# A change to a kernel

A Trainium2 kernel in Tile. Each change is traced through the code before it is run; then its result is given, and at the end why.

## The inputs

From the reference program:

~~~python
kernel_name = 'mk_decoder_preln_d1_seqx_r2_07b9dd'
~~~

The reference program's inputs, by name, type and shape:

~~~text
x: float32 [2, 2048, 512]
ctx_1024: float32 [2, 154, 512]
L0_attn_w_qkv: float32 [512, 1536]
L0_attn_proj_matrix: float32 [16, 32, 128]
L0_attn_w_out: float32 [512, 512]
L0_attn_b_out: float32 [512]
L0_xattn_Wq: float32 [512, 512]
L0_xattn_bq: float32 [512]
L0_xattn_Wk: float32 [512, 512]
L0_xattn_bk: float32 [512]
L0_xattn_Wv: float32 [512, 512]
L0_xattn_bv: float32 [512]
L0_xattn_Wo: float32 [512, 512]
L0_xattn_bo: float32 [512]
L0_ffn_router_w: float32 [512, 8]
L0_ffn_w_gate: float32 [8, 512, 256]
L0_ffn_w_up: float32 [8, 512, 256]
L0_ffn_w_down: float32 [8, 256, 512]
L0_ffn_ws_gate: float32 [512, 512]
L0_ffn_ws_up: float32 [512, 512]
L0_ffn_ws_down: float32 [512, 512]
~~~

## The kernel

This version passes the check below. Parts that the changes do not touch are left out, as marked.

~~~python
import math
from contextlib import ExitStack
import concourse.bass as bass
import concourse.tile as tile
from concourse import mybir
from concourse.masks import make_identity
from concourse._compat import with_exitstack
F32 = mybir.dt.float32
FR = mybir.dt.float32r
AF = mybir.ActivationFunctionType
ALU = mybir.AluOpType
AX = mybir.AxisListType
PSUM = bass.MemoryType.PSUM
DRAM = bass.MemoryType.DRAM
P = 128
D = 512
NC = D // P
H = 16
HD = 32
FEAT = 128
TB = 512
NT = TB // P
E = 8
TOPK = 6
F = 256
NF = F // P
LN_EPS = 1e-5
Z_EPS = 1e-8
LAG = 3
SC = 4
GROUP = 2
@with_exitstack
def decoder_layer(
    ctx: ExitStack,
    tc: tile.TileContext,
    x: bass.AP,
    ctx_t: bass.AP,
    w_qkv: bass.AP,
    proj: bass.AP,
    w_out: bass.AP,
    b_out: bass.AP,
    wq_t: bass.AP,
    wk_t: bass.AP,
    wv_t: bass.AP,
    wo_t: bass.AP,
    bq: bass.AP,
    bk: bass.AP,
    bv: bass.AP,
    bo: bass.AP,
    router_w: bass.AP,
    w_gate: bass.AP,
    w_up: bass.AP,
# ... lines 53 to 58 left out
):
    nc = tc.nc
    tokens = x.shape[0]
    nblk = tokens // TB
    bpb = nblk // batches
    keys = ctx_t.shape[1] // batches
    const = ctx.enter_context(tc.tile_pool(name="const", bufs=1))
    big = ctx.enter_context(tc.tile_pool(name="big", bufs=17))
    work = ctx.enter_context(tc.tile_pool(name="work", bufs=4))
    small = ctx.enter_context(tc.tile_pool(name="small", bufs=4))
    ps = ctx.enter_context(tc.tile_pool(name="ps", bufs=8 - SC, space=PSUM))
    sc = ctx.enter_context(tc.tile_pool(name="sc", bufs=SC, space=PSUM))
    dram = ctx.enter_context(tc.tile_pool(name="dram", bufs=1, space=DRAM))
    summed_up = ctx.enter_context(ExitStack())
    rows = ctx.enter_context(ExitStack())
    rowp = rows.enter_context(tc.tile_pool(name="rowp", bufs=1, side="right"))
    kvp = summed_up.enter_context(tc.tile_pool(name="kvp", bufs=4, side="right"))
    attending = ctx.enter_context(ExitStack())
    early = attending.enter_context(tc.tile_pool(name="early", bufs=5))
    ident = const.tile([P, P], F32, name="ident")
    make_identity(nc, ident)
    power = const.tile([P, 1], F32, name="power")
    nc.gpsimd.memset(power, -0.5)
    ones = const.tile([P, HD], F32, name="ones")
    nc.gpsimd.memset(ones, 1.0)
    def chunked(w):
        return w.rearrange("(c p) n -> p c n", p=P)
    def bank(name):
        return ps.tile([P, 512], F32, tag="ps", name=name)
    def eight(shape, dtype, name):
        return big.tile(shape, dtype, tag="b8", name=name)
    def half(name, dtype=F32):
        return work.tile([P, 512], dtype, tag="kp", name=name, bufs=9)
    def pair_of(name, n=TB):
        return work.tile([P, 2, n], FR, tag="hl", name=name, bufs=4)
    def tile_of(d, b, t):
        at = b * TB + t * P
        return d[at : at + P, :]
    def load_row(d, name):
        row = rowp.tile([P, D], F32, tag="row", name=name)
        nc.sync.dma_start(out=row, in_=d.to_broadcast([P, D]))
        return row
    def low(dst, src, hi, eng=None):
        (eng or nc.vector).tensor_tensor(dst, src, hi.bitcast(F32), ALU.subtract)
    def load_weight(w, name):
        raw = eight([P, NC, w.shape[1]], F32, f"raw_{name}")
        for k in range(NC):
            nc.sync.dma_start(out=raw[:, k], in_=w[k * P : (k + 1) * P, :])
        return [raw[:, k] for k in range(NC)]
    def split_weight(raw, name, busy=False):
        hi = eight([P, NC, D], FR, f"{name}_hi")
        lo = eight([P, NC, D], FR, f"{name}_lo")
        for k in range(NC):
            if isinstance(raw, list):
# ... lines 113 to 115 left out
            if busy:
                nc.gpsimd.tensor_scalar(hi[:, k], part, 1.0, None, ALU.mult)
            else:
                nc.scalar.copy(hi[:, k], part)
            low(lo[:, k], part, hi[:, k], nc.gpsimd if busy or k % 2 else nc.vector)
        return hi, lo
    TERMS = ((0, 0), (1, 0), (0, 1))
    def product(dst, pairs):
        todo = [(a[i], b[j]) for a, b in pairs for i, j in TERMS]
        for n, (a, b) in enumerate(todo):
            nc.tensor.matmul(dst, lhsT=a, rhs=b, start=n == 0, stop=n == len(todo) - 1)
            yield
    def project(dst, w, col, src):
        return product(
            dst,
            [
                (
                    (w[0][:, k, col : col + P], w[1][:, k, col : col + P]),
                    (src[0][:, k, :], src[1][:, k, :]),
                )
                for k in range(NC)
            ],
        )
    def times(dst, src, t, w):
        rows = slice(t * P, (t + 1) * P)
        return product(
            dst,
            [
                ((src[0][:, k, rows], src[1][:, k, rows]), (w[0][:, k, :], w[1][:, k, :]))
                for k in range(w[0].shape[1])
            ],
        )
    class Dense:
        def __init__(self):
            self.waiting = []
            self.timed = []
        def add(self, *parts):
            self.waiting += parts
        def after(self, n, do):
            self.timed.append([n, do])
        def tick(self):
            for timer in self.timed:
                timer[0] -= 1
            due = [t for t in self.timed if t[0] <= 0]
            self.timed = [t for t in self.timed if t[0] > 0]
            for _, do in due:
                do()
        def fill(self, n=None):
            while (self.waiting or self.timed) and (n is None or n > 0):
                if self.waiting:
                    try:
                        next(self.waiting[0])
                    except StopIteration:
                        self.waiting.pop(0)
                        continue
                self.tick()
                n = n and n - 1
        def run(self):
            while self.waiting:
                self.fill(1)
        def until(self, made, key):
            while key not in made:
                self.fill(1)
    dense = Dense()
    class Columns:
        first = True
        def batch(self):
            self.first = True
        def matmul(self, *args, **kw):
            ins = nc.tensor.matmul(*args, **kw)
            tc.keep_in_program_order(ins)
    columns = Columns()
    def fl(k, f):
        return int((k + 1) * f + 1e-6) - int(k * f + 1e-6)
    def normalize(xs, name, xn=None, pinned=False):
        xn = xs if xn is None else xn
        st = small.tile([P, 6], F32, tag="st", name=f"st_{name}")
        mv = small.tile([P, 2], F32, tag="mv", name=f"mv_{name}")
        sd = small.tile([P, 1], F32, tag="sd", name=f"sd_{name}")
        rs = small.tile([P, 1], F32, tag="rs", name=f"rs_{name}")
# ... lines 196 to 204 left out
    def transposed(xn, xt, t, name):
        pt = ps.tile([P, NC, P], F32, tag="ps", name=f"pt_{name}")
        for c in range(NC):
            nc.tensor.transpose(pt[:, c, :], xn[:, c * P : (c + 1) * P], ident)
        rows = slice(t * P, (t + 1) * P)
        nc.scalar.copy(xt[0][:, :, rows], pt)
        low(xt[1][:, :, rows], pt, xt[0][:, :, rows])
    def layernorm(d, b, at, xts, name):
        made = {}
        def values(t):
            if t == 0:
                xts[b] = new_xt(f"{name}{b}")
            made[t] = normalize(load_tile(d, at, t, f"{name}{b}_"), f"{name}{b}_{t}")
            yield from ()
        def turn(t):
            transposed(made.pop(t), xts[b], t, f"{name}{b}_{t}")
            yield
            yield
        return [values(t) for t in range(NT)], [turn(t) for t in range(NT)]
    def new_xt(name):
        return [eight([P, NC, TB], FR, f"{n}_{name}") for n in ("xh", "xl")]
    def load_tile(d, b, t, name):
        xs = work.tile([P, D], F32, tag="xs", name=f"xs{name}{b}_{t}", bufs=5)
        nc.sync.dma_start(out=xs, in_=tile_of(d, b, t))
        return xs
    def stack(dst, d, parts=(0, 1, 0)):
        for r, part in enumerate(parts):
            nc.sync.dma_start(
                out=dst[r * HD : (r + 1) * HD].bitcast(F32),
                in_=d[part].rearrange("(h d) n -> d h n", d=HD),
            )
    def store_pair(d, hl):
        nc.sync.dma_start(out=d.rearrange("r p n -> p r n"), in_=hl.bitcast(F32))
    open_early = [True]
    def out_tile(name, src, dst, row, parts, w):
        if open_early:
            xs = early.tile([P, D], F32, tag="eq", name=f"xr_{name}")
        else:
            xs = work.tile([P, D], F32, tag="xs", name=f"xr_{name}", bufs=5)
        nc.sync.dma_start(out=xs, in_=src)
        nc.gpsimd.tensor_tensor(xs, xs, row, ALU.add)
        po = bank(f"po_{name}")
        yield from product(po, [(part, (w[0][:, c, :], w[1][:, c, :])) for c, part in enumerate(parts)])
        nc.vector.tensor_tensor(xs, xs, po, ALU.add)
        dense.after(8, lambda: nc.sync.dma_start(out=dst, in_=xs))
    x1 = [dram.tile([TB, D], F32, name=f"x1_{b}") for b in range(nblk)]
    x2 = [dram.tile([TB, D], F32, name=f"x2_{b}") for b in range(nblk)]
# ... lines 252 to 259 left out
    raw = wk
    wk = [eight([P, NC, D], FR, f"wk_{i}") for i in ("hi", "lo")]
    for t in range(NT):
        pt = ps.tile([P, NC, P], F32, tag="ps", name=f"pt_a0_{t}")
        for c in range(NC):
            nc.tensor.transpose(pt[:, c, :], xs[t][:, c * P : (c + 1) * P], ident)
        hi, lo = (h[:, :, t * P : (t + 1) * P] for h in xts[0])
        a = nc.scalar.copy(hi, pt)
        b = nc.vector.tensor_tensor(lo, pt, hi.bitcast(F32), ALU.subtract)
        c = nc.scalar.copy(wk[0][:, t], raw[t])
        d = (nc.gpsimd if t % 2 else nc.vector).tensor_tensor(wk[1][:, t], raw[t], wk[0][:, t].bitcast(F32), ALU.subtract)
    praw = eight([3 * HD, H * FEAT], F32, "praw")
    for r in range(3):
        nc.sync.dma_start(out=praw[r * HD : (r + 1) * HD], in_=proj)
    wv = split_weight(wv, "wv")
    pst = eight([3 * HD, H * FEAT], FR, "pst")
    nc.vector.tensor_copy(pst, praw)
    rest = slice(2 * HD, 3 * HD)
    low(pst[rest], praw[rest], pst[rest])
    wq = split_weight(load_weight(w_qkv[:, :D], "wq"), "wq")
    prows = []
    def load_rows():
        raw = half("prow").rearrange("p (c f) -> p c f", c=NC)
        for h in range(4):
            nc.sync.dma_start(
                out=raw[h * HD : (h + 1) * HD],
                in_=proj.rearrange("d (c h f) -> d h c f", c=NC, h=4)[:, h],
            )
        pair = eight([P, 2, NC, FEAT], FR, "prows")
        nc.scalar.copy(pair[:, 0], raw)
        low(pair[:, 1], raw, pair[:, 0], nc.gpsimd)
        prows.append(pair)
    kvs, kszs, pkvs, kaccs, made_kv = [], [], [], [], []
    qd = [[dram.tile([2, P, TB], F32, name=f"qd{b}_{c}") for c in range(NC)] for b in range(nblk)]
    stks, vas, kps = {}, {}, {}
    def to_heads(hl, d, src):
        nc.scalar.copy(hl[:, 0], src)
        low(hl[:, 1], src, hl[:, 0])
        store_pair(d, hl)
    def features(src, name, e=None):
        e = half(f"e_{name}") if e is None else e
        nc.scalar.activation(e, src, AF.Relu, scale=-1.0)
        nc.scalar.activation(e, e, AF.Exp, scale=-1.0)
        nc.vector.scalar_tensor_tensor(e, src, 0.0, e, ALU.max, ALU.add)
        return e
    def key_chunk(b, c):
        pk = bank(f"pk{b}_{c}")
        yield from project(pk, wk, c * P, xts[b])
        kd = dram.tile([2, P, TB], F32, tag=f"kd{c}", name=f"kd{b}_{c}", bufs=2)
        to_heads(pair_of(f"khl{b}_{c}"), kd, pk)
        def read():
            stks[b, c] = eight([3 * HD, 4, TB], FR, f"kst{b}_{c}")
            stack(stks[b, c], kd)
        dense.after(8, read)
    def value_tile(b, t):
        if t == 0:
            vas[b] = eight([P, NT, D], F32, f"va{b}")
        pv = bank(f"pv{b}_{t}")
        yield from times(pv, xts[b], t, wv)
        nc.scalar.copy(vas[b][:, t], pv)
    def query_chunk(b, c):
        pq = bank(f"pq{b}_{c}")
        yield from project(pq, wq, c * P, xts[b])
        to_heads(pair_of(f"qhl{b}_{c}"), qd[b][c], pq)
    def key_features(b, c, t):
        if (b % bpb, c, t) == (0, 0, 0):
            bt = b // bpb
            kaccs.append(eight([P, H * FEAT], F32, f"kacc{bt}"))
            nc.gpsimd.memset(kaccs[bt], 0.0)
        rows = slice(t * P, (t + 1) * P)
        pp = sc.tile([P, 4, FEAT], F32, tag="sc", name=f"pp{b}_{c}_{t}")
        for h in range(4):
            head = slice((4 * c + h) * FEAT, (4 * c + h + 1) * FEAT)
            nc.tensor.matmul(
                pp[:, h], lhsT=stks[b, c][:, h, rows], rhs=pst[:, head], start=True, stop=True
            )
        kp = features(pp.rearrange("p h f -> p (h f)"), f"k{b}_{c}_{t}")
        acc = kaccs[b // bpb][:, c * 512 : (c + 1) * 512]
        nc.gpsimd.tensor_tensor(acc, acc, kp, ALU.add)
        kps[b, c, t] = kp
    def key_values(b, c, t):
        bt = b // bpb
        if len(pkvs) == bt:
            pkvs.append(ps.tile([P, NC, FEAT], F32, tag="ps", name=f"pkv{bt}"))
            made_kv.append(0)
        kp = kps.pop((b, c, t))
        for h in range(4):
            col = (4 * c + h) * HD
            columns.matmul(
# ... lines 349 to 352 left out
                stop=b % bpb == bpb - 1 and t == NT - 1,
                skip_group_check=True,
            )
        made_kv[bt] += 1
        if made_kv[bt] == bpb * NC * NT:
            summary(bt)
    def summary(bt):
        kvt = work.tile([P, NC, FEAT], F32, tag="kp", name=f"kvt{bt}", bufs=9)
        nc.vector.tensor_copy(kvt, pkvs[bt])
        pt = ps.tile([P, NC, P], F32, tag="ps", name=f"ptkv{bt}")
        for c in range(NC):
            nc.tensor.transpose(pt[:, c, :], kvt[:, c, :], ident)
        kvs.append(kvp.tile([P, H, HD], F32, tag="kv", name=f"kv{bt}"))
        nc.vector.tensor_copy(
            kvs[bt].rearrange("p h d -> p (h d)"), pt.rearrange("p c n -> p (c n)")
        )
        ksz = kvp.tile([P, NC, 4, HD], F32, tag="kv", name=f"ksz{bt}")
        nc.gpsimd.memset(ksz, 0.0)
        kszs.append(ksz)
        pks = bank(f"pks{bt}")
        for c in range(NC):
            nc.tensor.matmul(
                pks[c * HD : (c + 1) * HD, :],
                lhsT=ones,
                rhs=kaccs[bt][:, c * 512 : (c + 1) * 512],
                start=True,
                stop=True,
            )
        ks = half(f"ks{bt}")
        nc.vector.tensor_copy(ks, pks)
        dense.fill(0)
        pt = ps.tile([P, 4, P], F32, tag="ps", name=f"ptks{bt}")
        for h in range(4):
            nc.tensor.transpose(pt[:, h, :], ks[:, h * FEAT : (h + 1) * FEAT], ident)
        for c in range(NC):
            nc.vector.tensor_copy(ksz[:, c, :, c : c + 1], pt[:, :, c * HD : c * HD + 1])
    for b in range(nblk):
        ln, tr = layernorm(x, b + 1, b + 1, xts, "a") if b + 1 < nblk else ([], [])
        dense.add(key_chunk(b, 0), value_tile(b, 0), value_tile(b, 1), key_chunk(b, 1))
        dense.add(value_tile(b, 2), *ln[:1], value_tile(b, 3), *ln[1:2], key_chunk(b, 2), *ln[2:3])
        dense.add(*tr[:1], query_chunk(b, 0), *ln[3:], *tr[1:2], key_chunk(b, 3))
        dense.add(*tr[2:3], query_chunk(b, 1), *tr[3:], query_chunk(b, 2), query_chunk(b, 3))
    qsts, qps, pds, nums, numd, zrs, zds, ats = {}, {}, {}, {}, {}, {}, {}, {}
    def load_pair(b, c):
        two = eight([P, 2, 2, TB], FR, f"qh{b}_{c}")
        for i in range(2):
            qsts[b, c + i] = two[:, i]
            nc.sync.dma_start(
                out=two[:, i].bitcast(F32), in_=qd[b][c + i].rearrange("r p n -> p r n")
            )
    def load_queries(b, c):
        qsts[b, c] = eight([3 * HD, 4, TB], FR, f"qst{b}_{c}")
        stack(qsts[b, c], qd[b][c])
    def query_features(b, c, h):
        head = slice((4 * c + h) * FEAT, (4 * c + h + 1) * FEAT)
        pp = sc.tile([P, TB], F32, tag="sc", name=f"pqp{b}_{c}_{h}")
        nc.tensor.matmul(pp, lhsT=pst[:, head], rhs=qsts[b, c][:, h, :], start=True, stop=True)
        e = None
        if b < bpb and h:
            e = early.tile([P, TB], F32, tag="eq", name=f"eq{b}_{c}_{h}")
        qps[b, c, h] = features(pp, f"q{b}_{c}_{h}", e)
    def chunk_features(b, c):
        pps = [sc.tile([P, TB], F32, tag="sc", name=f"pqp{b}_{c}_{h}") for h in range(4)]
        for n, (i, j) in enumerate(TERMS):
            for h in (3, 2, 1, 0):
                rows = slice(h * HD, (h + 1) * HD)
                columns.matmul(
                    pps[h],
                    lhsT=prows[0][rows, i, c, :],
                    rhs=qsts[b, c][rows, j, :],
                    start=n == 0,
                    stop=n == 2,
                    skip_group_check=True,
                )
        for h in range(4):
            qps[b, c, h] = features(pps[h], f"q{b}_{c}_{h}")
    def numerators(b, c):
        if c == 0:
            if b < bpb:
                numd[b] = dram.tile([P, NC, TB], F32, name=f"numd{b}")
            else:
                nums[b] = eight([P, NC, TB], F32, f"num{b}")
        pn = bank(f"pn{b}_{c}")
        for h in (3, 2, 1, 0):
            columns.matmul(
                pn[h * HD : (h + 1) * HD, :],
                lhsT=kvs[b // bpb][:, 4 * c + h, :],
                rhs=qps[b, c, h],
                start=True,
                stop=True,
            )
        if b < bpb:
            num = half(f"num{b}_{c}")
            nc.vector.tensor_copy(num, pn)
            dense.after(8, lambda: nc.sync.dma_start(out=numd[b][:, c], in_=num))
        else:
            nc.vector.tensor_copy(nums[b][:, c], pn)
    def denominators(b, c):
        if c == 0:
            pds[b] = bank(f"pd{b}")
        for h in range(4):
            columns.matmul(
                pds[b][h * HD : (h + 1) * HD, :],
                lhsT=kszs[b // bpb][:, c, h, :],
                rhs=qps.pop((b, c, h)),
                start=c == 0,
                stop=c == NC - 1,
                skip_group_check=True,
            )
        if c == NC - 1:
            reciprocals(b, pds.pop(b))
    def reciprocals(b, pd):
        den = half(f"den{b}")
        nc.vector.tensor_scalar(den, pd, Z_EPS, None, ALU.add)
        dd = dram.tile([4, NC, TB], F32, name=f"dd{b}")
        for h in range(4):
            nc.sync.dma_start(out=dd[h], in_=den[h * HD : h * HD + NC, :])
        z = small.tile([P, H * TB // P], F32, tag="z", name=f"z{b}", bufs=1)
        flat = "h c n -> (h c n)"
        zd = dram.tile([4, NC, TB], F32, name=f"zd{b}")
        def turned():
            nc.sync.dma_start(out=z, in_=dd.rearrange(flat).rearrange("(p n) -> p n", p=P))
        def stored():
            tc.keep_in_program_order(nc.vector.reciprocal(z, z))
            nc.sync.dma_start(out=zd.rearrange(flat).rearrange("(p n) -> p n", p=P), in_=z)
        dense.after(16 if b < nblk - 1 else 10, turned)
        dense.after(60 if b <= bpb else 24 if b < nblk - 1 else 24, stored)
        zds[b] = zd
    def load_numerators(b):
        nums[b] = eight([P, NC, TB], F32, f"num{b}")
        nc.gpsimd.dma_start(out=nums[b], in_=numd[b])
    def load_reciprocals(b, c):
        two = pair_of(f"zr{b}_{c}").bitcast(F32)
        for h in range(4):
            nc.sync.dma_start(
                out=two[h * HD : (h + 1) * HD],
                in_=zds[b][h : h + 1, c : c + 2].to_broadcast([HD, 2, TB]),
            )
        for i in range(2):
            zrs[b, c + i] = two[:, i]
    def attended(b, c):
        if c == 0:
            ats[b] = [eight([P, NC, TB], FR, f"at{b}_{i}") for i in range(2)]
        at = nums[b][:, c]
        nc.gpsimd.tensor_tensor(at, at, zrs.pop((b, c)), ALU.mult)
        nc.scalar.copy(ats[b][0][:, c], at)
        low(ats[b][1][:, c], at, ats[b][0][:, c])
    def attention_out(b, t):
        if not 0 <= b < nblk:
            return
        rows = slice(t * P, (t + 1) * P)
        hi, lo = ats[b]
        parts = [(hi[:, c, rows], lo[:, c, rows]) for c in range(NC)]
        yield from out_tile(f"a{b}_{t}", tile_of(x, b, t), tile_of(x1[b], 0, t), bout, parts, wout)
    def attention_outs(b):
        return [attention_out(b, t) for t in range(NT)]
    scale = 1.0 / math.sqrt(HD)
    heads_rows = 4 * keys
    nj = -(-heads_rows // P)
    pairs = []
    for h in range(4):
        for j in range(nj):
            first, last = max(h * keys, j * P), min((h + 1) * keys, (j + 1) * P)
            if first < last:
                pairs.append((h, j, first - j * P, last - j * P, first - h * keys))
    order = sorted(range(len(pairs)), key=lambda i: ([p[0] for p in pairs[:i]].count(pairs[i][0]), i))
    nkeys = batches * keys
    bq_sb = const.tile([P, NC], F32, name="bq_sb")
    bk_sb = const.tile([P, NC], F32, name="bk_sb")
    nc.sync.dma_start(out=bq_sb, in_=bq)
    nc.sync.dma_start(out=bk_sb, in_=bk)
    ckd = [dram.tile([2, P, nkeys], F32, name=f"ckd{c}") for c in range(NC)]
    vd = [dram.tile([keys, D], F32, name=f"vd{bt}") for bt in range(batches)]
    ct = []
    def context_load():
        craw = eight([P, NC, nkeys], F32, "craw")
        nc.sync.dma_start(out=craw, in_=chunked(ctx_t))
        for i in range(2):
            ct.append(eight([P, NC, nkeys], FR, f"ct{i}"))
        nc.scalar.copy(ct[0], craw)
        low(ct[1], craw, ct[0], nc.gpsimd)
    def context_key(c, w):
        pk = bank(f"xpk{c}")[:, :nkeys]
        yield from project(pk, w, c * P, ct)
        kf = half(f"kf{c}")[:, :nkeys]
        nc.vector.tensor_scalar(kf, pk, bk_sb[:, c : c + 1], scale, ALU.add, ALU.mult)
        hl = pair_of(f"xkhl{c}", nkeys)
        nc.scalar.copy(hl[:, 0], kf)
        low(hl[:, 1], kf, hl[:, 0])
        store_pair(ckd[c], hl)
    def context_value(bt, first, w, row):
        n = min(P, keys - first)
        at = bt * keys + first
        pv = bank(f"xpv{bt}_{first}")
        yield from product(
            pv[:n, :],
            [
                (
                    (ct[0][:, k, at : at + n], ct[1][:, k, at : at + n]),
                    (w[0][:, k, :], w[1][:, k, :]),
                )
# ... lines 554 to 560 left out
    def load_keys(bt, c):
        ksts[bt, c] = res.tile([3 * HD, 4, keys], FR, tag="keys", name=f"xkst{bt}_{c}", bufs=4)
        for r, part in enumerate((0, 0, 1)):
            nc.gpsimd.dma_start(
                out=ksts[bt, c][r * HD : (r + 1) * HD].bitcast(F32),
                in_=ckd[c][part].rearrange("(h d) n -> d h n", d=HD)[
                    :, :, bt * keys : (bt + 1) * keys
                ],
            )
    def load_values(bt):
        vbd = vbp.tile([P, NC, len(pairs), HD], F32, tag="vbd", name=f"vbd{bt}")
        nc.gpsimd.memset(vbd, 0.0)
        for i, (h, _, r0, r1, key) in enumerate(pairs):
            nc.sync.dma_start(
                out=vbd[r0:r1, :, i, :],
                in_=vd[bt][key : key + r1 - r0].rearrange("k (c h d) -> k c h d", c=NC, h=4)[
                    :, :, h, :
                ],
            )
        vbds[bt] = vbd
    qts, xsts, es, atts, cxs = {}, {}, {}, {}, {}
    def cross_query(b, c):
        if b >= nblk:
            return
        pq = bank(f"xpq{b}_{c}")
        yield from project(pq, xwq, c * P, qts[b])
        hl = pair_of(f"xhl{b}_{c}")
        bias = bq_sb[:, c : c + 1]
        nc.scalar.activation(hl[:, 0], pq, AF.Identity, bias=bias)
# ... lines 590 to 592 left out
        d = dram.tile([2, P, TB], F32, tag=f"xqd{c}", name=f"xqd{b}_{c}", bufs=2)
        store_pair(d, hl)
        def read():
            xsts[b, c] = eight([3 * HD, 4, TB], FR, f"xst{b}_{c}")
            stack(xsts[b, c], d)
        dense.after(18, read)
    def scores(b, c, t):
        name = f"{b}_{c}_{t}"
        bt = b // bpb
        nb = small.tile([P, 4], F32, tag="nb", name=f"nb{name}")
        sm = small.tile([P, 4], F32, tag="sm", name=f"sm{name}")
        e = work.tile([P, 4, keys], F32, tag="kp", name=f"xe{name}", bufs=9)
        for g in range(2):
            two = slice(2 * g, 2 * g + 2)
            psc = sc.tile([P, 2, keys], F32, tag="sc", name=f"psc{name}_{g}")
            for i in range(2):
                h = 2 * g + i
                nc.tensor.matmul(
                    psc[:, i],
                    lhsT=xsts[b, c][:, h, t * P : (t + 1) * P],
                    rhs=ksts[bt, c][:, h, :],
                    start=True,
                    stop=True,
                )
            nc.vector.tensor_reduce(nb[:, two], psc, AX.X, ALU.max, negate=True)
            for i in range(2):
                h = 2 * g + i
# ... lines 620 to 623 left out
        nc.vector.reciprocal(sm, sm)
        nc.gpsimd.tensor_tensor(e, e, sm.unsqueeze(2).to_broadcast([P, 4, keys]), ALU.mult)
        es[b, c, t] = e.rearrange("p h k -> p (h k)")
    def turn(b, c, t):
        whole = nj - 1
        left = heads_rows - whole * P
        if t == 0:
            atts[b, c] = (
                eight([P, whole, TB], F32, f"att{b}_{c}"),
                half(f"rest{b}_{c}"),
                ps.tile([P, NT, P], F32, tag="ps", name=f"tail{b}_{c}"),
            )
        e = es.pop((b, c, t))
        att, rest, tail = atts[b, c]
        pt = ps.tile([P, whole, P], F32, tag="ps", name=f"xpt{b}_{c}_{t}")
        for j in range(whole):
            nc.tensor.transpose(pt[:, j, :], e[:, j * P : (j + 1) * P], ident)
        nc.tensor.transpose(tail[:left, t, :], e[:, whole * P :], ident)
        dst = att[:, :, t * P : (t + 1) * P]
        if t == NT - 1:
            nc.scalar.copy(dst, pt)
            nc.scalar.copy(rest[:left], tail[:left].rearrange("p t n -> p (t n)"))
        else:
            nc.vector.tensor_copy(dst, pt)
    def values(b, c):
        if c == 0:
            cxs[b] = [eight([P, NC, TB], FR, f"cx{b}_{i}") for i in range(2)]
        att, rest, _ = atts.pop((b, c))
        pc = bank(f"pc{b}_{c}")
# ... lines 653 to 668 left out
    def cross_out(b, t):
        if b < 0:
            return
        hi, lo = cxs[b]
        rows = slice(t * P, (t + 1) * P)
        parts = [(hi[:, c, rows], lo[:, c, rows]) for c in range(NC)]
        yield from out_tile(f"x{b}_{t}", tile_of(x1[b], 0, t), tile_of(x2[b], 0, t), bor, parts, xwo)
# ... lines 676 to 679 left out
    rw = const.tile([P, NC, HD], F32, name="rw")
    nc.gpsimd.memset(rw, 0.0)
    nc.sync.dma_start(out=rw[:, :, :E], in_=chunked(router_w))
    before = const.tile([P, E, E], F32, name="before")
# ... lines 684 to 694 left out
    xn2 = {b: dram.tile([TB, D], F32, name=f"xn2_{b}") for b in range(GROUP, nblk)}
    def expert_ahead(b):
        made = {}
        def values(t):
            if b < GROUP:
                made[t] = normalize(load_tile(x2[b], 0, t, f"f{b}_"), f"f{b}_{t}")
            else:
                made[t] = load_tile(xn2[b], 0, t, f"f{b}_")
            yield from ()
        def turn(t):
            if t == 0:
                raws[b] = eight([P, NC, TB], F32, f"xt{b}")
            pt = sc.tile([P, NC, P], F32, tag="sc", name=f"ptf{b}_{t}")
            xn = made.pop(t)
            for c in range(NC):
                nc.tensor.transpose(pt[:, c, :], xn[:, c * P : (c + 1) * P], ident)
            nc.scalar.copy(raws[b][:, :, t * P : (t + 1) * P], pt)
            yield
            yield
            if t == NT - 1 and b > 1 and b % GROUP == GROUP - 1:
                dense.after(16, lambda: route(b - b % GROUP))
        return [values(t) for t in range(NT)], [turn(t) for t in range(NT)]
    def normalize_ahead(b, t):
        xs = normalize(load_tile(x2[b], 0, t, f"n{b}_"), f"n{b}_{t}")
        dense.after(8, lambda: nc.sync.dma_start(out=tile_of(xn2[b], 0, t), in_=xs))
        yield from ()
    def route(b):
        ls = []
        for j in range(GROUP):
            pl = sc.tile([P, TB], F32, tag="sc", name=f"pl{b + j}")
# ... lines 725 to 736 left out
    def turn_scores(b, ls):
        lg = little("lg", b)
        for j in range(GROUP):
            pr = sc.tile([P, NT, NC, HD], F32, tag="sc", name=f"pr{b + j}")
# ... lines 741 to 750 left out
        m = small.tile([P, GROUP * NT], F32, tag="m", name=f"m{b}", bufs=1)
# ... lines 752 to 757 left out
    def little(tag, b):
        return small.tile(wide, F32, tag=tag, name=f"{tag}{b}", bufs=1)
    def rank(b, s, m):
        two = small.tile(wide, F32, tag="gates", bufs=2, name=f"gates{b}")
# ... lines 762 to 768 left out
        both = pair_of(f"gteq{b}").bitcast(F32)
        both = both.rearrange("p i (t e j) -> p i t e j", e=E, j=E)
# ... lines 771 to 775 left out
        def chosen():
            nc.vector.tensor_reduce(rk, gt, AX.X, ALU.add)
            nc.vector.scalar_tensor_tensor(two, rk, float(TOPK), s, ALU.is_lt, ALU.mult)
            for j in range(GROUP):
                gates[b + j] = two[:, j * NT : (j + 1) * NT]
                if b >= GROUP:
                    dense.after(14 + 14 * j, lambda at=b + j: store_gates(at))
        dense.after(14, chosen)
    gated = {g: dram.tile([E, GROUP, TB], F32, name=f"gated{g}") for g in range(GROUP, nblk, GROUP)}
    def store_gates(b):
        pgt = sc.tile([P, NT, P], F32, tag="sc", name=f"pgt{b}")
        for t in range(NT):
            nc.tensor.transpose(pgt[:E, t, :], gates[b][:, t, :], ident)
        gt = half(f"gt{b}")
        nc.scalar.copy(gt[:E], pgt[:E].rearrange("e t n -> e (t n)"))
        g = b - b % GROUP
        nc.sync.dma_start(out=gated[g][:, b - g, :], in_=gt[:E])
# ... lines 793 to 795 left out
    NP = 7
    KH = NC // 2
    quarter = [P, 2, KH, P]
    DH = D // 2
    LAST = len(todo3) - 1
    wdl = dram.tile([P, 2, NF, D], F32, name="wdl")
    ORDER = (0, 1, 5, 6, 2, 3, 4)
    wds = [dram.tile([P, NP, 2, DH], F32, name=f"wds{u}") for u in range(len(units))]
    wqs = [
        [dram.tile([P, 2, 2, 2, KH, P], F32, name=f"wqs{u}_{j}") for j in range(4)]
# ... lines 806 to 809 left out
    def load_unit(n):
        if n >= len(units):
            return
        g, up, dn, _ = units[n]
# ... lines 814 to 816 left out
        if n:
            rawd = late.tile([P, NF, D], F32, tag="rd", name=f"rd{n}", bufs=1)
# ... lines 819 to 822 left out
    def summed(a, b, op, name, shape, eager):
        s = half(name)
        s = s.rearrange("p (g k n) -> p g k n", g=2, k=KH) if len(shape) == 4 else s
        if eager:
            nc.vector.tensor_tensor(s, a, b, op)
        else:
            held(nc.gpsimd.tensor_tensor(s, a, b, op))
        return s
# ... lines 831 to 873 left out
            def store():
                for s, (h, f) in ((0, (0, 0)), (1, (0, 1)), (4, (1, 1))):
                    nc.sync.dma_start(
                        out=wds[u][:, ORDER.index(s)],
                        in_=wd[:, :, f, h * DH : (h + 1) * DH].bitcast(F32),
                    )
# ... lines 880 to 886 left out
        one, two = (half(f"ds{n}_{i}").rearrange("p (s n) -> p s n", s=2) for i in range(2))
        def total(dst, x, y, op):
            nc.gpsimd.tensor_tensor(dst, x, y, op)
# ... lines 890 to 897 left out
        def store():
            for i in range(2):
                at = 2 + 2 * i
                nc.sync.dma_start(out=wds[n][:, at : at + 2], in_=pair[:, i].bitcast(F32))
# ... lines 902 to 905 left out
        def less(dst, a, b):
            if g:
                held(nc.gpsimd.tensor_tensor(dst, a, b, ALU.subtract))
            else:
                nc.vector.tensor_tensor(dst, a, b, ALU.subtract)
# ... lines 911 to 969 left out
    def activated(n, i, f, dst, gate, up):
        nc.scalar.activation(dst, gate, AF.Silu)
        nc.vector.tensor_tensor(dst, dst, up, ALU.mult)
        if len(units) <= n < LAST:
            hidden(n, i, f, dst)
            return
        pair = pair_of(f"hp{n}_{i}_{f}")
        nc.scalar.copy(pair[:, 0], dst)
        low(pair[:, 1], dst, pair[:, 0], nc.gpsimd if i else nc.vector)
        hts[n, i, f] = pair[:, 0], pair[:, 1]
    hraw, hops, grows, dops, sumaccs = {}, {}, {}, {}, {}
    def load_gates(n):
        if len(units) <= n < len(todo3) and units[todo3[n][1]][3] is not None:
            group, e = todo3[n]
            grows[n] = []
            for j in range(GROUP):
                row = work.tile([P, TB], F32, tag="xs", name=f"gr{n}_{j}", bufs=5)
                nc.sync.dma_start(
                    out=row, in_=gated[group[0]][e : e + 1, j, :].to_broadcast([P, TB])
                )
                grows[n].append(row)
    def split(dst, src, eng):
        nc.scalar.copy(dst[0], src)
        low(dst[1], src, dst[0], eng)
    def hidden(n, i, f, h):
# ... lines 995 to 1008 left out
        eng[3].tensor_tensor(b21, b21, b22, ALU.subtract)
        one = eight([P, 2, 2, TB], FR, f"ht{n}_0")
        two = eight([P, 2, TB], FR, f"ht{n}_1")
        three = pair_of(f"ht{n}_2")
        for s, p, src in ((5, one[:, 0], b11), (2, one[:, 1], b22), (3, two, b12), (4, three, b21)):
            hops[n, s] = p[:, 0], p[:, 1]
            split(hops[n, s], src, nc.gpsimd if s in [2, 3, 4] else nc.vector)
    def load_down(n, half):
        if n == LAST:
            wdown[n] = eight([P, 2, NF, D], FR, f"wd{n}")
            nc.sync.dma_start(out=wdown[n].bitcast(F32), in_=wdl)
            return
        d = eight([P, 4 - half, 2, DH], FR, f"wdo{n}_{half}")
        nc.sync.dma_start(
            out=d.bitcast(F32), in_=wds[todo3[n][1]][:, 4 * half : min(NP, 4 * half + 4)]
        )
        for k in range(4 - half):
            dops[n, ORDER[4 * half + k]] = d[:, k]
    def down_products(n):
# ... lines 1028 to 1030 left out
        def part(s):
            if s == 0 and u == 0:
                for j in range(2):
                    sumaccs[g, j] = late.tile([P, 2, 2, TB], F32, tag="acc", name=f"sum{g}_{j}", bufs=2)
                sumaccs[g] = late.tile([P, 2, TB], F32, tag="rd", name=f"sum{g}", bufs=1)
            w, t = dops.pop((n, s)), hops.pop((n, s))
            new = s in (0, 5, 2)
            for i in range(2):
                if new:
                    banks[i] = sc.tile([P, TB], F32, tag="sc", name=f"pf{n}_{s}_{i}")
                for m, (p, q) in enumerate(TERMS):
                    nc.tensor.matmul(
                        banks[i],
                        lhsT=w[:, p, i * P : (i + 1) * P],
                        rhs=t[q],
                        start=new and m == 0,
                        stop=m == len(TERMS) - 1,
                        skip_group_check=True,
                    )
                    yield
# ... lines 1051 to 1058 left out
                }[s][:, i]
                if u == 0 and s not in (2, 3):
                    nc.scalar.copy(dst, banks[i])
                else:
                    nc.vector.tensor_tensor(dst, dst, banks[i], ALU.add)
# ... lines 1064 to 1067 left out
    def finished(g, j):
        b = g + j
        xb = []
        def part(t):
            if t == 0:
                xb.append(eight([P, NT, D], F32, f"xo{b}"))
                nc.sync.dma_start(out=xb[0], in_=x2[b].rearrange("(t p) d -> p t d", p=P))
            pt = sc.tile([P, NC, P], F32, tag="sc", name=f"pto{b}_{t}")
            for c in range(NC):
                nc.tensor.transpose(
                    pt[:, c, :], sumaccs[g, j][:, c // 2, c % 2, t * P : (t + 1) * P], ident
                )
            yield
# ... lines 1081 to 1088 left out
    def load_accs(group):
        for b in group:
            accs[b] = late.tile([P, NT, D], F32, tag="acc", name=f"acc{b}", bufs=2)
            for t in range(NT):
                nc.sync.dma_start(out=accs[b][:, t, :], in_=tile_of(x2[b], 0, t))
        yield from ()
    def down(n, i):
# ... lines 1096 to 1098 left out
        wd = wdown[n]
        pairs = [hts.pop((n, i, f)) for f in range(NF)]
        for t in range(NT):
            rows = slice(t * P, (t + 1) * P)
            pf = sc.tile([P, D], F32, tag="sc", name=f"pf{u}_{b}_{t}")
            yield from product(
                pf,
                [
                    ((s[0][:, rows], s[1][:, rows]), (wd[:, 0, f, :], wd[:, 1, f, :]))
                    for f, s in enumerate(pairs)
                ],
# ... lines 1110 to 1113 left out
            else:
                nc.vector.scalar_tensor_tensor(
                    acc, pf, gates[b][:, t, e : e + 1], acc, ALU.mult, ALU.add
                )
            if u == len(units) - 1:
# ... lines 1119 to 1123 left out
    def query_step(m):
        at, h = divmod(m, 4)
        if at < bpb * NC:
            if h == 0 and at + 1 < bpb * NC:
                load_queries(*chunks[at + 1])
            query_features(*chunks[at], h)
    def sums_step(m):
        columns.batch()
        ready = len(todo) if m >= (nblk - bpb) * per - shift else len(todo) - LAG + 1
        for i in reversed(range(ready)):
            key_values(*todo.pop(i))
        at, h = divmod(m, 4)
        if m >= 0 and at and h == 3:
            numerators(*chunks[at - 1])
            denominators(*chunks[at - 1])
    for n in range(nblk * per):
        b, c, t = n // per, n // NT % NC, n % NT
        dense.fill(58 if n == 0 else fl(n, 9.25) if n < 32 else fl(n, 9.5))
        if (b, c, t) == (nblk - 1, 0, 0):
            context_load()
        if (b, c, t) == (nblk - 1, 1, 0):
            xwk = split_weight(wk_t, "xwk")
            dense.add(*(context_key(i, xwk) for i in range(NC)))
        if (b, c, t) == (nblk - 1, 2, 0):
            xwv = split_weight(wv_t, "xwv")
            bvr = half("bvr")
            nc.sync.dma_start(out=bvr, in_=bv.to_broadcast([P, D]))
            for bt in range(batches):
                dense.add(*(context_value(bt, at, xwv, bvr) for at in range(0, keys, P)))
        if (b, c, t) == (nblk - 1, 3, 0):
            load_rows()
            load_numerators(0)
            load_reciprocals(0, 0)
            bout = load_row(b_out, "bout")
        dense.until(stks, (b, c))
        key_features(b, c, t)
        todo.append((b, c, t))
        m = n - bpb * per - shift
        if m == -4:
            load_queries(0, 0)
        if m >= 0:
            query_step(m)
        if n % 2 and len(todo) > LAG:
            sums_step(m)
    for m in range((nblk - bpb) * per - shift, (nblk - bpb) * per + NT):
        dense.fill(5)
        query_step(m)
        if m % 2:
            sums_step(m)
        if m % 4 == 2 and m < (nblk - bpb) * per:
            load_pair(bpb, 0)
        if m % 4 == 3 and m >= (nblk - bpb) * per:
            load_pair(bpb, 2)
            chunk_features(bpb, 0)
    wout = split_weight(w_out, "wout")
    steps = chunks[bpb * NC :]
    ahead = {n if n < 11 else n + 1 if n < 13 else n + 2: ((n - 1) // 2, (n - 1) % 2 * 2) for n in range(1, 15)}
    for n in range(len(steps) + 1):
        if n < len(steps):
            b, c = steps[n]
            if n % 2 and n + 3 < len(steps):
                load_pair(*steps[n + 3])
        if n + 1 in ahead:
            load_reciprocals(*ahead[n + 1])
        if n == 7:
            ln, tr = layernorm(x1[0], 0, 0, qts, "x")
            dense.add(*ln[:3])
            ln = ln[3:]
        if n == 8:
            dense.add(*tr[:1], *ln, *tr[1:])
        if n == 11:
            dense.add(*(cross_query(0, i) for i in range(NC)))
        for i in range(2):
            dense.fill(fl(2 * n + i, 13 if n < 12 else 14))
            if n in ahead:
                attended(ahead[n][0], ahead[n][1] + i)
                if ahead[n][1] and i:
                    whole = ahead[n][0]
                    if whole < nblk - 2:
                        dense.add(*attention_outs(whole))
                    if whole + 1 < bpb:
                        load_numerators(whole + 1)
            if i and n:
                columns.batch()
                numerators(*steps[n - 1])
                denominators(*steps[n - 1])
            if i and n + 1 < len(steps):
                chunk_features(*steps[n + 1])
        if n == 10:
            xwq = split_weight(wq_t, "xwq")
        if n == 11:
            open_early.clear()
            attending.close()
            res = attending.enter_context(tc.tile_pool(name="res", bufs=1))
            for i in range(NC):
                load_keys(0, i)
    summed_up.close()
    vbp = attending.enter_context(tc.tile_pool(name="vbp", bufs=1, side="right"))
    steps = [(b, c, t) for b in range(nblk) for c in range(NC) for t in range(NT)]
    for n in range(len(steps) + LAG + 1):
        if n < len(steps):
            b, c, t = steps[n]
            k = NT * c + t
            dense.until(xsts, (b, c))
            scores(b, c, t)
            if b == 0:
                if k == 0:
                    load_values(0)
                if k in (NC - 1 + 0, NC + 1 + 0):
                    load_reciprocals(nblk - 1, k - 0 - NC + 1)
                if NC + 0 <= k < 2 * NC + 0:
                    attended(nblk - 1, k - NC - 0)
                if k == 8:
                    bor = load_row(bo, "bor")
                    xwo = split_weight(wo_t, "xwo")
            if b == 0 and k == 0:
                ln, tr = layernorm(x1[1], 1, 0, qts, "x")
                outs = [[attention_out(nblk - i, t) for t in range(NT)] for i in (2, 1)]
                new = [cross_query(1, i) for i in range(NC)]
                kinds = {"L": ln, "a": outs[0], "T": tr, "b": outs[1], "q": new}
                dense.add(*(kinds[x].pop(0) for x in "LLLaTLTaTTaaqbqbqbqb"))
            if k == LAG + 0 and b:
                outs = [cross_out(b - 1, i) for i in range(NT)]
                new = [cross_query(b + 1, i) for i in range(NC)]
                if b + 1 < nblk:
                    ln, tr = layernorm(x1[b + 1], b + 1, 0, qts, "x")
                    kinds = {"L": ln, "o": outs, "T": tr, "q": new}
                    dense.add(*(kinds[x].pop(0) for x in "LLLoTLTTToqoqoqq"))
                else:
                    dense.add(outs[0], tr[0], ln[3], outs[1], *tr[1:])
            if b == nblk - 1 and k == 1:
# ... lines 1255 to 1275 left out
    def routed(b):
        route(b)
        yield from ()
# ... lines 1279 to 1282 left out
    attending.close()
    rows.close()
    late = ctx.enter_context(tc.tile_pool(name="late", bufs=2))
    uses = []
    for n in range(len(units), len(todo3) + 1):
        before_it = n - 1 >= len(units)
        if n < len(todo3):
            uses.append((n, "w", 0))
        if before_it:
            uses.append((n, "d", 0))
        if n < len(todo3):
            uses += [(n, "w", 1), (n, "w", 2)]
        if before_it and n <= LAST:
            uses.append((n, "d", 1))
        if n < len(todo3):
            uses.append((n, "w", 3))
    loaded = [0]
    def load_until(n, kind, j, more):
        if (n, kind, j) not in uses:
            return
        upto = min(uses.index((n, kind, j)) + 1 + more, len(uses))
        while loaded[0] < upto:
            m, k, i = uses[loaded[0]]
            loaded[0] += 1
            if k == "w":
                yield from prepare(m, i)
            else:
                load_down(m - 1, i)
        yield from ()
    places = [{p: k for k, p in enumerate(ps)} for ps in ((1,3,5,7,8,9,10), (1, 2, 3, 4, 5, 6, 7))]
    MORE = 3
    for n, (group, u) in enumerate(todo3):
        early_group = n < len(units)
        g = group[0]
        more = group[-1] + 1 < nblk
        ahead = [[], []]
        if u == len(units) - 2 and more:
            ahead = [expert_ahead(b) for b in range(group[-1] + 1, group[-1] + 3)]
        parts = products(n) if n else ready
        downs = [[] for _ in range(NP)]
# ... lines 1323 to 1332 left out
        for s, part in enumerate(parts):
            if not early_group:
                if s % 2 == 0:
                    dense.add(load_until(n, "w", s // 2, MORE))
            if n or s > 2:
                dense.add(part)
            if not early_group:
                if s in (0, 4):
                    dense.add(load_until(n, "d", s // 4, MORE))
# ... lines 1342 to 1344 left out
            if u == 0 and n and NP + s in places[n == len(units)]:
                dense.add(tokens_part(g, places[n == len(units)][NP + s]))
            if not n and s == 0:
                dense.add(prepare(0, 2), *(tokens_part(0, i) for i in (4, 5, 6)), prepare(0, 3))
            if not n and s == 5:
                dense.add(down_sums(0))
            if s == 1 and n and n <= len(units):
                dense.add(down(n - 1, 1))
            if s == 1 and not n:
                dense.add(load_accs(group))
            at = u - 1 if s == 3 else NT + 2 if s == 6 and u == 5 else -1
            at += s == 3 and u > 6
            if more and 0 <= at < GROUP * NT and u < len(units) - 2:
                dense.add(normalize_ahead(group[-1] + 1 + at // NT, at % NT))
            if ahead[0]:
                (ln, tr), (ln2, tr2) = ahead
                todo = (ln, [], tr[:2], tr[2:] + ln2, [], tr2[:2], tr2[2:])
                dense.add(*todo[s])
# ... lines 1363 to 1368 left out
        if early_group:
            dense.add(down(n, 0))
        if not n:
            load_unit(1)
        dense.run()
# ... lines 1374 to 1399 left out
):
# ... lines 1401 to 1403 left out
    def arr(a):
        return np.ascontiguousarray(np.asarray(a))
    def transposed(a):
        return np.ascontiguousarray(np.asarray(a).T)
# ... lines 1408 to 1434 left out
    for name, a in given.items():
        arrays[f"in_{name}"] = a
        aps[name] = nc.dram_tensor(f"in_{name}", a.shape, F32, kind="ExternalInput").ap()
    out = nc.dram_tensor("out_0", (batches * seq, d), F32, kind="ExternalOutput").ap()
# ... lines 1439 to 1443 left out
~~~

## The check

Each version is built for the chip and then run in the instruction-level simulator with its race detector on. The run must end, and the outputs must be finite and agree with the reference within bounds. A version can fail by a data race, a semaphore race, a deadlock, NaN or inf, wrong values, a read of memory that it has not written, or a refusal by the build. The simulator fills memory that was never written with NaN and refuses most reads of bytes that still belong to an earlier tile. Tile gives a tile its slot at its first write; tiles of one tag take their slots in the order in which the code first writes them, while other ready work may be reordered; a deadlock over slots is found when the kernel is built.

## Change 1, to the kernel above

~~~diff
--- before.py
+++ after.py
@@ -476,7 +476,7 @@
             tc.keep_in_program_order(nc.vector.reciprocal(z, z))
             nc.sync.dma_start(out=zd.rearrange(flat).rearrange("(p n) -> p n", p=P), in_=z)
         dense.after(16 if b < nblk - 1 else 10, turned)
-        dense.after(60 if b <= bpb else 24 if b < nblk - 1 else 24, stored)
+        dense.after(50 if b <= bpb else 24 if b < nblk - 1 else 24, stored)
         zds[b] = zd
     def load_numerators(b):
         nums[b] = eight([P, NC, TB], F32, f"num{b}")
@@ -1153,7 +1153,6 @@
         if (b, c, t) == (nblk - 1, 3, 0):
             load_rows()
             load_numerators(0)
-            load_reciprocals(0, 0)
             bout = load_row(b_out, "bout")
         dense.until(stks, (b, c))
         key_features(b, c, t)
@@ -1183,8 +1182,10 @@
             b, c = steps[n]
             if n % 2 and n + 3 < len(steps):
                 load_pair(*steps[n + 3])
-        if n + 1 in ahead:
-            load_reciprocals(*ahead[n + 1])
+        if n == 0:
+            load_reciprocals(*ahead[1])
+        if n + 2 in ahead:
+            load_reciprocals(*ahead[n + 2])
         if n == 7:
             ln, tr = layernorm(x1[0], 0, 0, qts, "x")
             dense.add(*ln[:3])
~~~

### Trace

1. The diff, hunk by hunk.
   - Hunk 1: in `reciprocals`, the tick delay of `stored` goes from 60 to 50 for `b <= bpb`. It touches `z` (tag "z", bufs=1) and DRAM tile `zd{b}`.
   - Hunk 2: `load_reciprocals(0, 0)` is dropped from the key-phase loop. This removes one "hl" tile (bufs=4) and its four DMAs.
   - Hunk 3: in the chunk loop, `load_reciprocals(*ahead[1])` is issued at n == 0, and every other load moves from `n + 1 in ahead` to `n + 2 in ahead`. It touches tag "hl", `zrs` and the reads of `zds[b]`.

2. The constants follow from the printed lines. `ahead` maps 1..10 to themselves, 11 to 12, 12 to 13, 13 to 15 and 14 to 16. Values: 1:(0,0), 2:(0,2), 3:(1,0), 4:(1,2), 5:(2,0), 6:(2,2), 7:(3,0), 8:(3,2), 9:(4,0), 10:(4,2), 12:(5,0), 13:(5,2), 15:(6,0), 16:(6,2). Key 16 must be reached by `range(len(steps) + 1)`, and block 7 is handled later by `attended(nblk - 1, ...)`. So nblk = 8, `steps` has 16 chunks, and bpb = 4. The definition of `chunks` is not printed; its uses fit block order, giving steps[n] = (4 + n//4, n%4).

3. Does dropping the early load lose data? The old code loaded (0,0) there and again at n = 0 through `n + 1 in ahead`. The new n == 0 line still issues it, and `attended(0, 0)` first pops `zrs` at n = 1. Closed by `load_reciprocals(*ahead[1])`.

4. Slots of "hl": at n = 0 there are (0,0) and (0,2), and at n = 1 (1,0) joins. `attended` at n = 1 consumes both halves of (0,0). About three long-lived pairs exist at a time against four slots. The `cross_query` pairs queued at n = 11 are used by their own store and leave. No later release is needed by an earlier tile, so no cycle appears here.

5. Who writes `zd{b}` before each load? The write is in `stored`, which is emitted only when `dense.tick()` has run the delay down. Ticks occur only in `dense.fill`. `reciprocals(b)` is called from `denominators(b, 3)`, and in this loop that is `denominators(*steps[n - 1])` at i = 1, after that i's fill.

6. Blocks 0 to 3: block 3's denominators for c = 3 come when `at - 1` is 15, h = 3, so m = 67. The extra loop runs m up to `(nblk - bpb) * per + NT - 1` = 64 + 3 = 67 with per = 16, so they fall on its last trip. Block 3's load (3,0), key 7, is now at n = 5; trips 0 to 4 give 5 * 26 = 130 ticks against 50. Block 0's denominators come at m = 19, so 48 trips of at least 5 ticks pass before n = 0. Closed.

7. Block 4: steps[3] = (4,3), so `reciprocals(4)` runs at n = 4, i = 1. Load (4,0), key 9, is now at the top of n = 7. Trips 5 and 6 give four fills of `fl(.., 13)` = 13, that is 52 ticks. The delay is now 50, so `stored` is emitted with two ticks to spare. Hunk 1 closes this one; 60 would not have fitted.

8. Block 5: steps[7] = (5,3), at n = 8, i = 1. Load (5,0), key 12, is now at the top of n = 10. Trip 9 gives 26 ticks against 24. Closed with two to spare.

9. Block 6: steps[11] = (6,3), so `reciprocals(6)` runs at n = 12, i = 1. Load (6,0), key 15, is now issued when n + 2 = 15, at the top of n = 13. Between them are the rest of trip n = 12 (`chunk_features(*steps[13])`) and `load_pair(...)` guarded by `n + 3 < len(steps)`, false for 13 + 3 = 16. None of these ticks. Zero ticks have passed against 16 for `turned` and 24 for `stored`. In the old code the load was at n = 14, after two fills of 14, that is 28 ticks.

10. Could an exception hide this? `zds[b] = zd` is set inside `reciprocals`, so the lookup succeeds. `load_reciprocals(6, 0)` then records four DMAs from `zds[6][h : h + 1, 0 : 2]`, while the only write to `zd6` is recorded during n = 13's fills. Dependencies follow recorded accesses, so no earlier write exists for the read to wait on. Since `zd6` is its own name in a bufs=1 DRAM pool, no other tile's write supplies the bytes.

11. Remaining: load (6,2), key 16, is at n = 14, after 28 ticks of trip 13, so it is good. Block 7's loads at cross-phase k = 3 are unchanged. Hunk 3's added DMAs use the sync queue, SBUF and DRAM only, which is legal.

12. Weighing: the block 6 read ahead of its writer holds on every schedule, since the order is fixed while the code is traced. Forecast: the version fails with a read of `zd6` before anything has written it. NaN reaching `attended(6, ...)` would be the later symptom.

Verdict before the run: it reads memory that it has not written, or goes out of bounds (chance of passing: 3 in 100).

### Result

The version produced NaN or inf.

~~~text
NonfiniteError: zd6_6547 has 32768 nan elements, 100%
~~~

## Trying a fix

Step 9 found this fault. In the message, `zd6` is block 6's reciprocal tile, and 32768 is 32 * 2 * 512, one head's broadcast read in `load_reciprocals(6, 0)`. All of it is NaN at n = 13, since `stored` needs 24 ticks and the load follows none.

~~~diff
--- before.py
+++ after.py
@@ -1183,7 +1183,7 @@
             if n % 2 and n + 3 < len(steps):
                 load_pair(*steps[n + 3])
-        if n == 0:
-            load_reciprocals(*ahead[1])
-        if n + 2 in ahead:
+        if n in (0, 14):
+            load_reciprocals(*ahead[n + 1])
+        if n + 2 in ahead and n != 13:
             load_reciprocals(*ahead[n + 2])
         if n == 7:
~~~

Pair (6, 0) is now loaded at n = 14, after the two fills of 14 in trip 13: 28 ticks against 24. Its use stays at n = 15, and every other load keeps its earlier place. Blocks 4 and 5 have 52 ticks against 50 and 26 against 24. Two "hl" pairs are loaded in trip 14, with (5, 2) already used in trip 13, so four slots should suffice. A slot cycle with the cross queries is the small remaining risk. Chance of passing: 90 in 100.

The patched version passed the check.

The run confirms that the read of `zd6` now follows its write, and no slot deadlock appeared; the patched version was not run on a chip. The patch cures the fault: the reads for (6, 0) are traced after `stored`. It gives up the one-trip advance for that load alone and keeps the rest of the change. No other printed load precedes its writer, though blocks 4 and 5 keep margins of only two ticks.

## Why change 1 failed

Tile's rule decides: dependencies are tracked from traced accesses, so a read traced before the only write of its bytes gets nothing to wait on. The traced order comes from the code, where `tick` emits the writer. Before the change, `if n + 1 in ahead` put both fills of trip 13 between arming the timer and the load. A chip would be harmed too (not run): the DMA has no earlier write to wait for and would fetch whatever that DRAM held.

The trace in hindsight. The cause was found: step 9 decided it, and step 10 drew the consequence.

Step 12 misplaces the symptom. It says "NaN reaching `attended(6, ...)` would be the later symptom", but NaN was the first report, and it was reported on the DRAM tile itself. The verdict's class, a read of unwritten memory, was not the class reported, although the fault behind it is the same.

Steps 7, 8 and 9 hold in their tick counts. Step 2 rests on the unprinted `chunks` and infers the sizes; the message and the passing patch fit that inference. Step 4's slot argument is only approximate ("About three"), but the patched version was built and passed, so no deadlock over slots exists in it. Step 11 places block 7's loads at k = 3 alone. The printed line loads (7, 0) at k = 3 and (7, 2) at k = 5; both are unchanged, so nothing turns on it.

To carry over. When a load is moved earlier against a writer that is emitted by a tick countdown, count the ticks between the call that arms the timer and the load for every block. Include the places where an index map such as `ahead` skips values.
